# A change to a kernel

A Trainium2 kernel in raw Bass. Each change is traced through the code before it is run; then its result is given, and at the end why.

## The inputs

The reference program's inputs, by name, type and shape:

~~~text
x: float32 [8, 256, 256]
ctx_2048: float32 [8, 64, 256]
mask_Bx1xSxS2_ff0: float32 [8, 1, 256, 64]
mask_BxS2_ik0: int32 [8, 64]
L0_xattn_Wq: float32 [256, 256]
L0_xattn_bq: float32 [256]
L0_xattn_Wk: float32 [256, 64]
L0_xattn_bk: float32 [64]
L0_xattn_Wv: float32 [256, 64]
L0_xattn_bv: float32 [64]
L0_xattn_Wo: float32 [256, 256]
L0_xattn_bo: float32 [256]
L0_xattn_gamma: float32 [256]
L0_xattn_beta: float32 [256]
L1_xattn_q_w: float32 [256, 256]
L1_xattn_q_b: float32 [256]
L1_xattn_kv_w: float32 [256, 512]
L1_xattn_kv_b: float32 [512]
L1_xattn_out_w: float32 [256, 256]
L1_xattn_out_b: float32 [256]
L1_xattn_postnorm_w: float32 [256]
L1_xattn_mlp_w1: float32 [256, 1024]
L1_xattn_mlp_b1: float32 [1024]
L1_xattn_mlp_w2: float32 [1024, 256]
L1_xattn_mlp_b2: float32 [256]
L2_xattn_w_q: float32 [256, 256]
L2_xattn_w_k: float32 [256, 256]
L2_xattn_w_v: float32 [256, 256]
L2_xattn_w_o: float32 [256, 256]
L2_xattn_alpha: float32 []
L3_xattn_ln1_scale: float32 [256]
L3_xattn_ln1_offset: float32 [256]
L3_xattn_wq1: float32 [256, 2048]
L3_xattn_bq1: float32 [2048]
L3_xattn_wk1: float32 [256, 2048]
L3_xattn_bk1: float32 [2048]
L3_xattn_wv1: float32 [256, 2048]
L3_xattn_bv1: float32 [2048]
L3_xattn_wo1: float32 [2048, 256]
L3_xattn_bo1: float32 [256]
L3_xattn_bias_k1: float32 [1, 1, 16, 128]
L3_xattn_bias_v1: float32 [1, 1, 16, 128]
L3_xattn_ln2_scale: float32 [256]
L3_xattn_ln2_offset: float32 [256]
L3_xattn_wq2: float32 [256, 2048]
L3_xattn_bq2: float32 [2048]
L3_xattn_wk2: float32 [256, 2048]
L3_xattn_bk2: float32 [2048]
L3_xattn_wv2: float32 [256, 2048]
L3_xattn_bv2: float32 [2048]
L3_xattn_wo2: float32 [2048, 256]
L3_xattn_bo2: float32 [256]
L3_xattn_bias_k2: float32 [1, 1, 16, 128]
L3_xattn_bias_v2: float32 [1, 1, 16, 128]
L3_xattn_ln_mlp_scale: float32 [256]
L3_xattn_ln_mlp_offset: float32 [256]
L3_xattn_w_fc1: float32 [256, 1024]
L3_xattn_b_fc1: float32 [1024]
L3_xattn_w_fc2: float32 [1024, 256]
L3_xattn_b_fc2: float32 [256]
~~~

## The kernel

This version passes the check below. Parts that the changes do not touch are left out, as marked.

~~~python
from contextlib import ExitStack
import numpy as np
import concourse.bass as bass
from concourse import mybir
F32 = mybir.dt.float32
I32 = mybir.dt.int32
F32R = mybir.dt.float32r
F16 = mybir.dt.float16
BF16 = mybir.dt.bfloat16
ALU = mybir.AluOpType
ACT = mybir.ActivationFunctionType
X = mybir.AxisListType.X
# ... lines 13 to 19 left out
P = 128
D = 256
KT = D // P
B = 8
S = 256
SC = 64
QT_B = S // P
NQ = B * QT_B
T = B * S
C = B * SC
# ... lines 30 to 34 left out
QUADS, PIECES, UNITS = H1 // 4, 5, 2 * H1
# ... lines 36 to 39 left out
WHOLE = float(2 ** 15)
F = 1024
FT = F // P
CH = 512
NCH = T // CH
QC = CH // P
SCALE2 = float(1.0 / np.sqrt(np.float32(D)))
# ... lines 47 to 61 left out
W2 = dict(wq=(0, 512), wkT=(512, 512), wvT=(1024, 512), woT=(1536, 512))
BUN = 4 * D + 4 + H3
class Steps:
    def __init__(self, sem, name, steps):
        self.sem, self.steps, self.per, self.k = sem(name), list(steps), len(steps), 0
        assert len(set(self.steps)) == self.per, name
    def now(self, i, step):
        return (i + 1) * self.per + (self.steps.index(step) + 1)
    def prev(self, i, step):
        return i * self.per + (self.steps.index(step) + 1)
    def end(self, iterations):
        return (iterations + 1) * self.per
    def did(self, step):
        assert self.steps[self.k % self.per] == step, (step, self.steps[self.k % self.per])
        self.k += 1
        return 1
class Tally:
    def __init__(self, sem, name, per, owned):
        self.sem, self.per, self.seed = sem(name), per, per + 1
# ... lines 81 to 83 left out
    def end(self, iterations):
        return self.at(iterations, -1)
class LaterTally(Tally):
    def __init__(self, earlier, iterations, per):
        self.sem, self.per, self.seed = earlier.sem, per, earlier.end(iterations)
# ... lines 89 to 93 left out
def build(nc, io, out):
    ctx = ExitStack()
    with ctx:
        def sem(name):
            return ctx.enter_context(nc.semaphore(name))
        def sb(name, shape, dt=F32, where=ctx):
            return where.enter_context(nc.sbuf_tensor(name, shape, dt))
        ps = ctx.enter_context(nc.psum_tensor("ps", [P, 8, 512], F32))
        xr = sb("xr", [P, NQ, D])
        cT = sb("cT", [P, KT, C])
# ... lines 104 to 106 left out
        alpha = sb("alpha", [P, 1])
        ident = cst[:, 0:P]
# ... lines 109 to 119 left out
        def wt(tile, cols, name):
            a, n = cols[name]
            return tile[:, a:a + n].rearrange("p (k n) -> p k n", k=KT)
# ... lines 123 to 181 left out
        attn01.close()
        mlp1 = ExitStack()
        def mlp_tiles(m, raw_a, raw_b, where):
            part = lambda name, shape: [sb(f"{name}{m}_{c}", shape, F32R, where=where) for c in ("high", "low")]
            return dict(raw_a=raw_a, raw_b=raw_b, wa=part("wa", [P, KT, F]), wb=sb(f"wb{m}", [P, FT, 2, D], F32R, where=where),
                        h=part("hid", [P, FT, CH]), hf=[sb(f"hidf{m}_{t}", [P, CH], where=where) for t in range(2)],
# ... lines 188 to 206 stand in the diff
        v3 = sb("v3", [P, B, HP, D], where=late)
        gb3 = sb("gb3", [P, KT, H3], where=late)
# ... lines 209 to 246 left out
        ppe = Steps(sem, "prep_pe", ["k0", "v0", "v1"])
        pdv = Steps(sem, "prep_dve", ["ones", "k0", "v0", "m1", "v1"])
        ppo = Steps(sem, "prep_pool", ["ones"])
# ... lines 250 to 260 left out
        E1 = tallies("l1_pe", own_pe, k_ctx=1, q=1, k=1, v=1, scores=UNITS, max_turned=1, pieces=QUADS * PIECES, heads=QUADS,
                     heads_back=2, heads_turned=1, projected=1, normed_turned=1)
        A1 = tallies("l1_act", own_act, q=1, k=1, q_high=1, k_high=1, v=1, max_high=1, weights=QUADS * PIECES, heads=QUADS,
                     heads_turned=1, normed_turned=1, k_ctx=1, k_ctx_high=1)
        D1t = tallies("l1_dve", own_dve, maxima=UNITS, max_low=1, inverse=2, heads=2, sums=1, squares=2,
                      mean=1, normed=1)
        G1 = tallies("l1_pool", own_pool, k_ctx_rest=1, k_ctx_mid=1, k_ctx_low=1, rows=2, values_zero=2, values_ones=2, q_rest=1, k_rest=1, q_mid=1, k_mid=1, q_low=1, k_low=1, values=1,
                     mask=1, bias=1, root=1)
# ... lines 269 to 273 left out
        def mlp_counts(earlier, iterations, **names):
            return {k: LaterTally(earlier[name], 1 if name.startswith("k_ctx") else iterations, per)
                    for k, (name, per) in names.items()}
        EM = [mlp_counts(E1, B, up=("scores", FT), down=("heads", QC), turned=("heads_back", QC))]
        AM = [mlp_counts(A1, B, gelu=("weights", FT), h_high=("heads", FT), xc=("heads_turned", QC), wa_high=("q_high", 4))]
        DM = [mlp_counts(D1t, B, h_low=("maxima", FT), wa_low=("inverse", 4), wb_high=("squares", 4), x_high=("sums", 1),
                         stats=("heads", QC), mean=("mean", QC), eps=("normed", QC), normed=("max_low", QC))]
        DM[0].update(mlp_counts(G1, B, first=("k_ctx_rest", QC), rows=("k_ctx_mid", QC)))
        GM = [mlp_counts(G1, B, x_low=("q_low", 1), wb_low=("k_low", 4), root=("root", QC), xb=("bias", QC))]
        for of, steps in ((EM, dict(up=FT, down=QC, turned=QC)), (AM, dict(gelu=FT, h_high=FT, xc=QC, wa_high=4)),
                          (DM, dict(h_low=FT, wa_low=4, wb_high=4, x_high=1, stats=QC, mean=QC, eps=QC, normed=QC, first=QC, rows=QC)),
                          (GM, dict(x_low=1, wb_low=4, root=QC, xb=QC))):
# ... lines 286 to 300 stand in the diff
        GH = counting_on(G0s, ones="k_high", bias_mid="k_low", bias="values")
        E3 = tallies("attn_pe", own_pe, normed=2, scores=2, turned_a=2, turned_b=2, turned_bias=2, out=2)
        D3t = tallies("attn_dve", own_dve, stats=2, mean=2, eps=2, normed=2, bias_read=2, max=2, max_bias=2, shifted=2, shifted_bias=2,
                      sum=2, sum_bias=2, inverse=2, weight_bias=2, rows=2)
        A3 = tallies("attn_act", own_act, normed=2, weights=2, copied_a=2, copied_b=2, copied_bias=2)
# ... lines 306 to 308 left out
        def settle(eng):
            eng.nop(nofuse=True)
# ... lines 311 to 329 left out
        def slot(n):
            out = []
            for at, step in enumerate(SLOT):
                k = SLOT[:at].count(step)
                if step in "Vh":
                    quad = QUADS * n + k - 1
                    if 0 <= quad < QUADS * B:
                        out.append((step, quad // QUADS, quad % QUADS))
                elif in_range(n + OF_BATCH[step]):
                    out.append((step, n + OF_BATCH[step], k))
# ... lines 340 to 345 stand in the diff
            sp.dma_start(w0[:, :], io["w0"]).then_inc(dma_w0, 16)
            sp.dma_start(cst[:, :], io["const"]).then_inc(dma_k, 16)
            sp.dma_start(vec[:, :], io["vecs"]).then_inc(dma_k, 16)
            sp.dma_start(xT[:, :, 0:S], io["xT"][:, :, 0:S]).then_inc(dma_xT0, 16)
            sp.dma_start(w1[:, :], io["w1"]).then_inc(dma_w1, 16)
            sp.dma_start(xT[:, :, S:T], io["xT"][:, :, S:T]).then_inc(dma_xT, 16)
            sp.dma_start(xr[:, :, :], x_rows).then_inc(dma_x, 16)
            sp.dma_start(alpha[:, :], io["alpha"].partition_broadcast(P)).then_inc(dma_rowv, 16)
            sp.dma_start(row1[:, :, :], io["rows"][0:len(ROWS) - 3, :].partition_broadcast(P)).then_inc(dma_rowv, 16)
            sp.dma_start(row3[:, :, :], io["rows"][len(ROWS) - 3:, :].partition_broadcast(P)).then_inc(dma_rowv, 16)
            def wait(t, i, k=0):
                sp.wait_ge(t.sem, t.at(i, k))
                settle(sp)
# ... lines 359 to 403 left out
            for t in (E1["v"], E1["k"]):
                sp.wait_ge(t.sem, t.end(B))
            sp.dma_start(m1["raw_a"], io["m1a"]).then_inc(dma_m1, 16)
            sp.dma_start(m1["raw_b"], io["m1b"]).then_inc(dma_m1, 16)
# ... lines 408 to 413 stand in the diff
                sp.dma_start(bun[m % BUNS], io[f"heads{m // H3}"][m % H3, :, :]).then_inc(dma_bun[m % BUNS], 16)
            wait(EH["rest"], 2 * H3 - 1)
            sp.dma_start(m3["raw_a"], io["m3a"]).then_inc(dma_m3, 16)
            sp.dma_start(m3["raw_b"], io["m3b"]).then_inc(dma_m3, 16)
            for i in range(NCH):
                for t in range(QC):
                    wait(DM[1]["rows"], i, t)
                    sp.dma_start(out_rows[:, i * QC + t, :], xr[:, i * QC + t, :]).then_inc(dma_out, 16)
            sp.wait_ge(dma_out, 16 * NQ)
# ... lines 423 to 429 stand in the diff
            pe.wait_ge(dma_c, 16)
            pe.wait_ge(dma_w0, 16)
            for mt in range(KT):
                for kt in range(KT):
                    last = mm(ps[:, mt, :], wt(w0, W0, "wk")[:, kt, mt * P:(mt + 1) * P], cT[:, kt, :],
                              start=kt == 0, stop=kt == KT - 1)
            last.then_inc(ppe.sem, ppe.did("k0"))
# ... lines 437 to 445 left out
            def wait(t, i, k=0):
                pe.wait_ge(t.sem, t.at(i, k))
# ... lines 448 to 471 left out
                last.then_inc(E0["scores"].sem, 1)
# ... lines 473 to 519 left out
                    last.then_inc(E0["projected"].sem, 1)
# ... lines 521 to 556 left out
                   start=True, stop=True).then_inc(E1["scores"].sem, 1)
# ... lines 558 to 574 left out
                last.then_inc(E1["pieces"].sem, 1)
# ... lines 576 to 604 left out
                last.then_inc(E1["projected"].sem, 1)
# ... lines 606 to 609 left out
                   ).then_inc(E1["max_turned"].sem, 1)
# ... lines 611 to 620 left out
            for n in SLOTS:
                if n == -2:
                    values_ctx1()
                for move, i, k in slot(n):
# ... lines 625 to 664 left out
                    elif move == "W":
                        if in_range(n - 1):
                            wait(D1t["heads"], n - 1, 1)
                        else:
                            wait(A1["q"], n + 3)
# ... lines 670 to 674 left out
            def mlp_turn(i, t):
                wait(DM[1]["normed"], i, t)
                wait(AM[1]["xc"], i, t - 2)
                for kt in range(KT):
                    last = tr(ps[:, 6 + t % 2, kt * P:(kt + 1) * P], hnm[t % 2][:, kt * P:(kt + 1) * P], ident)
                last.then_inc(EM[1]["turned"].sem, 1)
            def mlp_up(m, w, i, f):
                wait(AM[m]["gelu"], i, f - 2)
                if f == 0:
                    wait(DM[m]["x_high"], i)
                    wait(GM[m]["x_low"], i)
                if i == 0 and f % 2 == 0:
                    wait(AM[m]["wa_high"], 0, f // 2)
                    wait(DM[m]["wa_low"], 0, f // 2)
                for n, (a, b) in enumerate(PARTS):
                    for kt in range(KT):
# ... lines 691 to 696 stand in the diff
                    wait(DM[m]["rows"], i, t - QC)
                for f in range(FT):
                    if first == 0:
                        wait(DM[m]["h_low"], i, f)
# ... lines 701 to 706 stand in the diff
                        last = mm(ps[:, 2 + t, 0:D], low, w["wb"][:, f, 0, :], start=False, stop=f == FT - 1)
                        if f == FT - 1:
                            last.then_inc(EM[m]["down"].sem, 1)
            def mlp_products(m, w):
# ... lines 711 to 713 left out
                for i in range(NCH):
                    for f in range(FT):
                        mlp_up(m, w, i, f)
                        if m and i + 1 < NCH and 2 <= f < 2 + QC:
                            mlp_turn(i + 1, f - 2)
                    for t in range(0, QC, 2):
                        mlp_down(m, w, i, t)
# ... lines 721 to 775 stand in the diff
                            wv=w[:, 2 * D:3 * D].rearrange("p (k n) -> p k n", k=KT), wo=w[:, 3 * D:4 * D],
                            bq=w[:, 4 * D + 1:4 * D + 2], bias_k=w[:, 4 * D + 3:4 * D + 4], bias_v=w[:, 4 * D + 4:BUN])
            def head_keys_values(m):
                w = head_weights(m)
                pe.wait_ge(dma_bun[m % BUNS], 16 * (m // BUNS + 1))
                wait(DH["keys"], m - 1)
                for kt in range(KT):
                    last = mm(ps[:, 0, :], w["wk"][:, kt, :], cT[:, kt, :], start=kt == 0, stop=kt == KT - 1)
                last.then_inc(EH["keys"].sem, 1)
                wait(AH["values"], m - 1)
                for kt in range(KT):
                    last = mm(ps[:, 4, :], w["wv"][:, kt, :], cT[:, kt, :], start=kt == 0, stop=kt == KT - 1)
                last.then_inc(EH["values"].sem, 1)
# ... lines 789 to 794 left out
                last.then_inc(EH["scores"].sem, 1)
# ... lines 796 to 816 left out
            def attend(a):
                def wait(t, i, k):
                    pe.wait_ge(t.sem, t.at(i, k + a * B * t.per))
# ... lines 820 to 827 left out
                def scores(i, k, first=False):
# ... lines 829 to 843 left out
                    last.then_inc(E3["scores"].sem, 1)
# ... lines 845 to 878 left out
                turn_normed(0, 2, first=True)
                scores(0, 1, first=True)
                with pe.Fori(0, B - 2) as i:
                    batch(i)
                batch(B - 2, left=4)
# ... lines 884 to 891 stand in the diff
                heads_of(a)
                for t in (DH["small"], DH["bias_values"], DH["out"], AH["out"], AH["scores"], AH["bias"], GH["bias"]):
                    pe.wait_ge(t.sem, t.end((a + 1) * H3))
                attend(a)
            pe.wait_ge(D3t["rows"].sem, attn_end(D3t["rows"], 1))
# ... lines 897 to 899 left out
        def _(act):
            def copy(o, x, bias=0.0, scale=1.0):
# ... lines 902 to 909 stand in the diff
                act.wait_ge(t.sem, t.at(i, k))
            act.dma_start(mask0[:, :, :], io["mask0"].rearrange("b o (t p) k -> p (b o t) k", p=P)).then_inc(dma_m, 16)
# ... lines 912 to 914 left out
            wait(E1["k_ctx"], 0)
            for mt in range(KT):
                last = copy(tc1[:, mt, :], ps[:, 4 + mt, :], bias=pvec("L1_bk", mt))
            last.then_inc(A1["k_ctx"].sem, 1)
            wait(A1["k_ctx"], 0)
            copy(pc1[:, 0, :, :], tc1[:, :, :]).then_inc(A1["k_ctx_high"].sem, 1)
            def weights0(i, u):
                wait(G0s["shifted"], i, u)
                exp(p0[u][:, :], p0[u][:, :]).then_inc(A0["weights"].sem, 1)
            def slot0(i, u, first=False, final=False, after=False):
                k = tail0(u, first, after)
                if not after:
                    wait(E0["heads"], i, u - 2)
                    for half, name in ((0, "a"), (1, "b")):
                        wait(E0[f"turned_{name}"], i, u)
                        last = copy(ph0[u % 2][:, 4 * half:4 * half + 4, :], ps[:, 4 + half, :].rearrange("p (k n) -> p k n", k=4),
                                    scale=WHOLE)
# ... lines 932 to 938 left out
                    last.then_inc(A0["normed_turned"].sem, 1)
# ... lines 940 to 945 left out
                    last.then_inc(A0["heads_turned"].sem, 1)
# ... lines 947 to 975 left out
                exp(pT1[quad % 2][r][:, :], ps[:, 2 + (QUADS * PIECES * i + p) % 3, :], scale=SCALE1).then_inc(A1["weights"].sem, 1)
# ... lines 977 to 998 left out
                copy(mp1[:, 0, :], ps[0:QT_B * H1, 7, 0:P]).then_inc(A1["max_high"].sem, 1)
            for t in (D0t["normed"], G0s["rows"], E0["normed_turned"]):
                act.wait_ge(t.sem, t.end(B))
            for n in SLOTS:
                for move, i, k in slot(n):
# ... lines 1004 to 1013 left out
                    elif move == "t":
                        if i:
                            wait(E1["projected"], i - 1)
# ... lines 1017 to 1021 left out
            def mlp_columns(i, t):
                wait(EM[1]["turned"], i, t)
                wait(GM[1]["x_low"], i - 1)
                for kt in range(KT):
# ... lines 1026 to 1031 stand in the diff
                    cols = slice(n * F // 4, (n + 1) * F // 4)
                    copy(w["wa"][0][:, :, cols], w["raw_a"][:, :, cols]).then_inc(AM[m]["wa_high"].sem, 1)
                if m:
                    for t in range(QC):
                        mlp_columns(0, t)
                for i in range(NCH):
                    for f in range(FT):
                        wait(EM[m]["up"], i, f)
                        wait(DM[m]["h_low"], i, f - 2)
                        nc.scalar.activation(w["hf"][f % 2][:, :], ps[:, f % 2, :], func, bias=fvec(m, f)
                                             ).then_inc(AM[m]["gelu"].sem, 1)
                        wait(EM[m]["down"], i, -1)
                        wait(AM[m]["gelu"], i, f)
# ... lines 1045 to 1069 stand in the diff
                copy(vh[m % 2][:, :], ps[:, 4, :], bias=bun[m % BUNS][:, 4 * D + 2:4 * D + 3]).then_inc(AH["values"].sem, 1)
            def head_copies(m):
                h, t = m % H3, m % 2
                cols = slice(h * SC, (h + 1) * SC)
                wait(EH["scores"], m)
                for mt in range(KT):
                    last = copy(g3[:, mt, :, cols], ps[:, 1 + mt, :].rearrange("p (b k) -> p b k", b=B))
                last.then_inc(AH["scores"].sem, 1)
                wait(EH["bias"], m)
                copy(bt3[:, :, cols], ps[0:SPLIT_ROWS[-1] + 1, 3, :].rearrange("p (b k) -> p b k", b=B)).then_inc(AH["bias"].sem, 1)
# ... lines 1080 to 1088 left out
            def attend(a):
                def wait(t, i, k):
                    act.wait_ge(t.sem, t.at(i, k + a * B * t.per))
# ... lines 1092 to 1098 left out
                def weights(i, k):
                    wait(D3t["shifted_bias"], i, k)
                    exp(p3[k % 2][:, :], p3[k % 2][:, :], scale=SCALE3).then_inc(A3["weights"].sem, 1)
# ... lines 1102 to 1119 left out
                weights(0, 0)
                weights(0, 1)
                with act.Fori(0, B - 2) as i:
                    batch(i)
                batch(B - 2, left=4)
# ... lines 1125 to 1132 stand in the diff
                heads_of(a)
                for t in (EH["rest"], DH["bias_values"], DH["bias_rest"], DH["out"], GH["bias"]):
                    act.wait_ge(t.sem, t.end((a + 1) * H3))
                attend(a)
            act.wait_ge(E3["out"].sem, attn_end(E3["out"], 1))
            act.wait_ge(D3t["rows"].sem, attn_end(D3t["rows"], 1))
            mlp_gelu(1, m3, dma_m3, ACT.Gelu)
# ... lines 1140 to 1146 stand in the diff
            def step(s, i, name, ins):
                ins.then_inc(s.sem, s.did(name))
                dve.wait_ge(s.sem, s.now(i, name))
            step(pdv, 0, "ones", v.memset(ones[:, :], 1.0))
            dve.wait_ge(dma_k, 32)
            dve.wait_ge(ppe.sem, ppe.now(0, "k0"))
# ... lines 1153 to 1182 left out
            def wait(t, i, k=0):
                dve.wait_ge(t.sem, t.at(i, k))
            def own(t, i, k, ins):
                ins.then_inc(t.sem, 1)
                dve.wait_ge(t.sem, t.at(i, k))
# ... lines 1188 to 1204 left out
                v.tensor_reduce(mx0[u][:, :], p, X, ALU.max).then_inc(D0t["maxima"].sem, 1)
# ... lines 1206 to 1271 left out
                                ).then_inc(D1t["maxima"].sem, 1)
# ... lines 1273 to 1315 left out
            def mlp_normed(i, t):
# ... lines 1317 to 1321 left out
                v.tensor_scalar(mv[:, 2:3], mv[:, 1:2], EPS3, None, ALU.add).then_inc(DM[1]["eps"].sem, 1)
                wait(GM[1]["root"], i, t)
                wait(EM[1]["turned"], i, t - 2)
                v.tensor_scalar(hnm[t % 2][:, :], rows, mv[:, 0:1], mv[:, 3:4], ALU.subtract, ALU.mult
                                ).then_inc(DM[1]["normed"].sem, 1)
            def mlp_input_high(m, w, i):
                if m:
                    wait(AM[1]["xc"], i, QC - 1)
# ... lines 1330 to 1335 stand in the diff
                    for t in range(QC):
                        mlp_normed(0, t)
                mlp_input_high(m, w, 0)
                for n in range(4):
                    cols = slice(n * F // 4, (n + 1) * F // 4)
                    wait(AM[m]["wa_high"], 0, n)
                    v.tensor_tensor(w["wa"][1][:, :, cols], w["raw_a"][:, :, cols], w["wa"][0][:, :, cols].bitcast(F32), ALU.subtract
                                    ).then_inc(DM[m]["wa_low"].sem, 1)
                for n in range(4):
                    f = slice(2 * n, 2 * n + 2)
                    v.tensor_copy(w["wb"][:, f, 0, :], w["raw_b"][:, f, :]).then_inc(DM[m]["wb_high"].sem, 1)
                for i in range(NCH):
                    for f in range(FT):
                        wait(AM[m]["h_high"], i, f)
                        v.tensor_tensor(w["h"][1][:, f, :], w["hf"][f % 2][:, :], w["h"][0][:, f, :].bitcast(F32), ALU.subtract
                                        ).then_inc(DM[m]["h_low"].sem, 1)
                        if m and i + 1 < NCH and 1 <= f < 1 + QC:
                            mlp_normed(i + 1, f - 1)
# ... lines 1354 to 1395 stand in the diff
                v.tensor_scalar(kh[m % 2][:, :], ps[:, 0, :], bun[m % BUNS][:, 4 * D:4 * D + 1], None, ALU.add
                                ).then_inc(DH["keys"].sem, 1)
            def head_copies(m):
                h, t = m % H3, m % 2
                cols = slice(h * SC, (h + 1) * SC)
                wait(AH["bias"], m)
                wait(GH["bias"], m - 2)
# ... lines 1403 to 1418 left out
            def attend(a):
                def wait(t, i, k):
                    dve.wait_ge(t.sem, t.at(i, k + a * B * t.per))
# ... lines 1422 to 1450 left out
                def inverse(i, k):
# ... lines 1452 to 1454 left out
                    own3("sum", i, k, v.tensor_reduce(sm3[t][:, :], p3[t][:, 0:KEYS3].rearrange("p (h k) -> p h k", k=SC), X, ALU.add))
# ... lines 1456 to 1461 left out
                    v.tensor_tensor(rows(i, k), ps[:, 7, 0:D], xb3[k % 2][:, :], ALU.add).then_inc(D3t["rows"].sem, 1)
# ... lines 1463 to 1483 left out
            for a in range(2):
                if a == 1:
# ... lines 1486 to 1493 stand in the diff
                    dve.wait_ge(t.sem, t.end((a + 1) * H3))
                attend(a)
            dve.wait_ge(E3["out"].sem, attn_end(E3["out"], 1))
            mlp_rows(1, m3, dma_m3)
# ... lines 1498 to 1504 stand in the diff
            pool.wait_ge(dma_k, 32)
            def root(dst, src):
                return g.tensor_tensor(dst, src, const("minus_half"), ALU.pow)
            def xq(i, t):
                return xr[:, bass.ds(2 * i + t, 1), :].rearrange("p o n -> p (o n)")
            def wait(t, i, k=0):
                pool.wait_ge(t.sem, t.at(i, k))
            def keys0(i):
                wait(E0["scores"], i, -1)
                settle(pool)
                k = kbd[:, :, bass.ds(i, 1), :].rearrange("p k o n -> p k (o n)")
                g.tensor_copy(kp0[0][:, :, :], k).then_inc(G0s["k_high"].sem, 1)
# ... lines 1517 to 1538 left out
                                  ).then_inc(G0s["values"].sem, 1)
# ... lines 1540 to 1591 left out
                g.tensor_copy(vt1[i % 2][:, 2, :, 0:D1 + 1], vc1[:, i, :, :]).then_inc(G1["values"].sem, 1)
# ... lines 1593 to 1597 left out
                alone1(G1["mask"], i, 0, g.tensor_copy(
                    ks1[i % 3][MASK_ROW:MASK_ROW + 1, :, S:KEYS1],
                    mask1[MASK_ROW:MASK_ROW + 1, i * SC:(i + 1) * SC].unsqueeze(1).broadcast_to([1, H1, SC])))
# ... lines 1601 to 1604 left out
                                ALU.add).then_inc(G1["bias"].sem, 1)
# ... lines 1606 to 1641 left out
            def mlp_low(m, w, bias):
# ... lines 1643 to 1651 left out
                for i in range(NCH):
# ... lines 1653 to 1657 left out
                    for t in range(QC):
                        wait(DM[m]["rows"], i, t - 2)
                        g.tensor_tensor(w["xb"][t % 2][:, :], xr[:, i * QC + t, :], prow(bias), ALU.add).then_inc(GM[m]["xb"].sem, 1)
            pool.wait_ge(E1["normed_turned"].sem, E1["normed_turned"].end(B))
# ... lines 1662 to 1673 stand in the diff
                low = br3[t][:, :].rearrange("p (b k) -> p b k", b=B)
                mid_row, low_row = (slice(r, r + 1) for r in SPLIT_ROWS[1:])
# ... lines 1676 to 1679 left out
                g.tensor_tensor(bt3[low_row, :, cols], low[low_row], bt3[low_row, :, cols], ALU.subtract).then_inc(GH["bias"].sem, 1)
            def attend(a):
                def wait(t, i, k):
                    pool.wait_ge(t.sem, t.at(i, k + a * B * t.per))
# ... lines 1684 to 1686 left out
                def weights(i, k):
# ... lines 1688 to 1691 left out
                                    ).then_inc(G3["weights"].sem, 1)
                def bias(i, k):
                    wait(D3t["rows"], i, k - 2)
                    settle(pool)
                    g.tensor_tensor(xb3[k % 2][:, :], xq(i, k), prow(f"bo{a + 1}"), ALU.add).then_inc(G3["bias"].sem, 1)
# ... lines 1697 to 1705 left out
                weights(0, 0)
                weights(0, 1)
                with pool.Fori(0, B - 2) as i:
                    batch(i)
                batch(B - 2, left=4)
# ... lines 1711 to 1718 stand in the diff
                g.memset(one3[:, :], 1.0)
                g.memset(ones3[:, :], 0.0).then_inc(GH["ones"].sem, 1)
# ... lines 1721 to 1730 left out
            pool.wait_ge(D3t["rows"].sem, attn_end(D3t["rows"], 1))
            mlp_low(1, m3, "b_fc2")
def kernel(**inputs):
# ... lines 1734 to 1743 left out
    rows = np.arange(P)
    const = np.concatenate([
        np.eye(P, dtype=f), (rows[:, None] // D0 % 4 == np.arange(4)).astype(f),
        (rows[:, None] // D1 % 2 == np.arange(2)).astype(f), (rows[:, None] // HALF == np.arange(2)).astype(f),
        np.full((P, 1), -0.5, f)], 1)
    kv, kvb = a["L1_xattn_kv_w"].reshape(D, D, 2), a["L1_xattn_kv_b"].reshape(D, 2)
# ... lines 1750 to 1782 left out
        "w2": np.concatenate([tiles(a["L2_xattn_w_q"]), tiles(a["L2_xattn_w_k"].T), tiles(a["L2_xattn_w_v"].T),
                              tiles(a["L2_xattn_w_o"].T)], 1),
# ... lines 1785 to 1795 left out
~~~

## The check

Each version is built for the chip and then run in the instruction-level simulator with its race detector on. The run must end, and the outputs must be finite and agree with the reference within bounds. A version can fail by a data race, a semaphore race, a deadlock, NaN or inf, wrong values, a read of memory that it has not written, or a refusal by the build. The simulator fills memory that was never written with NaN and refuses most reads of bytes that still belong to an earlier tile.

## Change 1, to the kernel above

~~~diff
--- before.py
+++ after.py
@@ -188,19 +188,16 @@
                         x=[part(f"xp{t}_", [P, KT, CH]) for t in range(2)],
                         xb=[sb(f"xbm{m}_{t}", [P, D], where=where) for t in range(2)])
         m1 = mlp_tiles(1, xT[:, 0, :].rearrange("p (k f) -> p k f", k=KT), xT[:, 1, :].rearrange("p (f d) -> p f d", f=FT), mlp1)
+        k2 = sb("k2", [P, KT, B, SC], where=mlp1)
+        v2 = sb("v2", [SC, B, D], where=mlp1)
+        x2T = [sb(f"x2T{t}", [P, KT, P], where=mlp1) for t in range(2)]
+        p2 = [sb(f"p2_{t}", [P, SC], where=mlp1) for t in range(2)]
+        pT2 = [sb(f"pT2_{t}", [SC, P], where=mlp1) for t in range(2)]
+        sm2 = [sb(f"sm2_{t}", [P, 4], where=mlp1) for t in range(2)]
         w2 = sb("w2", [P, 2048], where=mlp1)
+        t2 = sb("t2", [P, KT, C], where=mlp1)
         mlp1.close()
         early.close()
-        l2 = ExitStack()
-        k2 = sb("k2", [P, KT, B, SC], where=l2)
-        v2 = sb("v2", [SC, B, D], where=l2)
-        t2 = sb("t2", [P, 2, KT, C], where=l2)
-        x2 = [sb(f"x2_{t}", [P, D], where=l2) for t in range(2)]
-        x2T = [sb(f"x2T{t}", [P, KT, P], where=l2) for t in range(2)]
-        p2 = [sb(f"p2_{t}", [P, SC], where=l2) for t in range(2)]
-        pT2 = [sb(f"pT2_{t}", [SC, P], where=l2) for t in range(2)]
-        sm2 = [sb(f"sm2_{t}", [P, 4], where=l2) for t in range(2)]
-        l2.close()
         upto2.close()
         late = ExitStack()
         g3 = sb("g3", [P, KT, B, KEYS3], where=late)
@@ -286,15 +283,12 @@
             turns = lambda k: 1 if k in ("wa_high", "wa_low", "wb_high", "wb_low") else NCH
             of.append({k: LaterTally(of[0][k], turns(k) if k not in ("turned", "xc", "stats", "mean", "eps", "normed", "root") else 0, per)
                        for k, per in steps.items()})
-        pe2p = Steps(sem, "l2_prep_pe", ["k", "kq", "v", "vo"])
-        dv2p = Steps(sem, "l2_prep_dve", ["k", "kq", "v", "vo"])
-        two = lambda *names: [n % t for n in names for t in range(2)]
-        e2 = Steps(sem, "l2_pe", two("xt%d", "s%d", "pt%d", "o%d"))
-        a2 = Steps(sem, "l2_act", two("xt%d", "exp%d", "pt%d"))
-        d2 = Steps(sem, "l2_dve", [n % t for t in range(2) for n in ("m%d", "max%d")]
-                   + [n % t for t in range(2) for n in ("s%d", "sum%d")] + two("y%d"))
+        E2 = mlp_counts(E1, B, keys=("q", 1), keys_q=("k", 1), values=("v", 1), values_out=("max_turned", 2), turned=("pieces", 1),
+                        scores=("heads_turned", 1), weights_turned=("projected", 1), out=("normed_turned", 1))
+        A2 = mlp_counts(A1, B, keys=("q", 1), keys_q=("k", 1), values=("k_high", 1), values_out=("v", 2), turned=("max_high", 1),
+                        weights=("normed_turned", 1), weights_turned=("k_ctx_high", 1))
+        D2 = mlp_counts(G1, B, maxima=("q_rest", 1), shift=("k_rest", 1), sum=("q_mid", 1), inverse=("k_mid", 1), rows=("mask", 1))
         vbz = [sem(f"bias_values_zero{a}") for a in range(2)]
-        g2 = Steps(sem, "l2_pool", two("x%d"))
         EH = counting_on(E0, keys="q", values="scores", scores="turned_a", bias="turned_b", out="heads", rest="projected")
         DH = counting_on(D0t, keys="q", bias_rest="q_high", out="q_low", small="masked", bias_values="maxima")
         AH = counting_on(A0, values="weights", scores="high", bias="heads_turned", out="normed_turned")
@@ -340,6 +334,16 @@
             return out
         def in_range(i):
             return 0 <= i < B
+        PREP2 = {0: "Kk", 3: "Qq", 6: "Vv", 9: "Ww", 12: "Ww"}
+        TILE2 = {0: "Xx", 2: "Sm", 3: "es", 5: "Tc", 7: "Oy"}
+        def step2(i, h):
+            if i == 0:
+                return [(move, h // 12) for move in PREP2.get(h, "")]
+            out = []
+            for t in reversed(range(QC)):
+                out += [(move, (i - 1) * QC + t) for move in TILE2.get(h - 2 * t, "")]
+            return out
+        STEPS2 = 16
         @block.sync
         def _(sp):
             sp.dma_start(cT[:, :, :], io["ctxT"]).then_inc(dma_c, 16)
@@ -408,6 +412,8 @@
             for t in (E1["normed_turned"], D1t["normed"], A1["normed_turned"]):
                 sp.wait_ge(t.sem, t.end(B))
             sp.dma_start(w2[:, :], io["w2"]).then_inc(dma_w2, 16)
+            sp.wait_ge(A2["values_out"].sem, A2["values_out"].end(1))
+            settle(sp)
             for m in range(2 * H3):
                 if m >= BUNS:
                     wait(EH["rest"], m - BUNS)
@@ -423,7 +429,7 @@
         @block.tensor
         def _(pe):
             mm, tr = nc.tensor.matmul, nc.tensor.transpose
-            for s in [ppe, pe2p, e2]:
+            for s in [ppe]:
                 pe.sem_inc(s.sem, s.per)
             for s in own_pe:
                 pe.sem_inc(s.sem, s.seed)
@@ -691,6 +697,55 @@
                         last = mm(ps[:, f % 2, :], w["wa"][a][:, kt, f * P:(f + 1) * P], w["x"][i % 2][b][:, kt, :],
                                   start=n == 0 and kt == 0, stop=n == len(PARTS) - 1 and kt == KT - 1)
                 last.then_inc(EM[m]["up"].sem, 1)
+            def move2(move, k):
+                if move == "K" or move == "V":
+                    if move == "K":
+                        pe.wait_ge(dma_w2, 16)
+                    else:
+                        wait(A2["keys_q"], 0)
+                    for mt in range(KT):
+                        for kt in range(KT):
+                            last = mm(ps[:, 6 + mt, :], wt(w2, W2, "wkT" if move == "K" else "wvT")[:, kt, mt * P:(mt + 1) * P], cT[:, kt, :],
+                                      start=kt == 0, stop=kt == KT - 1)
+                    last.then_inc(E2["keys" if move == "K" else "values"].sem, 1)
+                elif move == "Q":
+                    wait(A2["keys"], 0)
+                    for mt in range(KT):
+                        for kt in range(KT):
+                            last = mm(ps[:, 6 + mt, :], wt(w2, W2, "wq")[:, kt, mt * P:(mt + 1) * P], t2[:, kt, :],
+                                      start=kt == 0, stop=kt == KT - 1)
+                    last.then_inc(E2["keys_q"].sem, 1)
+                elif move == "W":
+                    wait(A2["values"], 0)
+                    wait(A2["values_out"], 0, k - 1)
+                    for b in range(4 * k, 4 * k + 4):
+                        for kt in range(KT):
+                            last = mm(ps[0:SC, 6 + b // 2 % 2, (b % 2) * D:(b % 2 + 1) * D], t2[:, kt, b * SC:(b + 1) * SC],
+                                      wt(w2, W2, "woT")[:, kt, :], start=kt == 0, stop=kt == KT - 1)
+                    last.then_inc(E2["values_out"].sem, 1)
+                elif move == "X":
+                    wait(DM[0]["rows"], k // QC, k % QC)
+                    wait(A2["turned"], k - 2)
+                    if k == 0:
+                        wait(A2["values_out"], 0, 1)
+                    for kt in range(KT):
+                        last = tr(ps[:, 6, k % 2 * D + kt * P:k % 2 * D + (kt + 1) * P], xr[:, k, kt * P:(kt + 1) * P], ident)
+                    last.then_inc(E2["turned"].sem, 1)
+                elif move == "S":
+                    wait(A2["turned"], k)
+                    wait(A2["weights"], k - 2)
+                    for kt in range(KT):
+                        last = mm(ps[:, 7, D + k % 2 * SC:D + (k % 2 + 1) * SC], x2T[k % 2][:, kt, :], k2[:, kt, k // QT_B, :],
+                                  start=kt == 0, stop=kt == KT - 1)
+                    last.then_inc(E2["scores"].sem, 1)
+                elif move == "T":
+                    wait(A2["weights"], k)
+                    wait(A2["weights_turned"], k - 1)
+                    tr(ps[0:SC, 7, D + P:D + 2 * P], p2[k % 2][:, :], ident).then_inc(E2["weights_turned"].sem, 1)
+                elif move == "O":
+                    wait(A2["weights_turned"], k)
+                    wait(D2["rows"], k - 1)
+                    mm(ps[:, 7, 0:D], pT2[k % 2][:, :], v2[:, k // QT_B, :], start=True, stop=True).then_inc(E2["out"].sem, 1)
             def mlp_down(m, w, i, first):
                 tiles = (first, first + 1)
                 for t in tiles:
@@ -701,6 +756,9 @@
                     if i == 0 and first == 0 and f % 2 == 0:
                         wait(DM[m]["wb_high"], 0, f // 2)
                         wait(GM[m]["wb_low"], 0, f // 2)
+                    if m == 0:
+                        for move, k in step2(i, FT * (first // 2) + f):
+                            move2(move, k)
                     for t in tiles:
                         high, low = (h[:, f, t * P:(t + 1) * P] for h in w["h"])
                         mm(ps[:, 2 + t, :], high, w["wb"][:, f, :, :].rearrange("p c d -> p (c d)"), start=f == 0, stop=False)
@@ -721,55 +779,9 @@
             pe.wait_ge(A1["normed_turned"].sem, A1["normed_turned"].end(B))
             pe.wait_ge(D1t["normed"].sem, D1t["normed"].end(B))
             mlp_products(0, m1)
-            pe.wait_ge(dma_w2, 16)
-            pe.wait_ge(DM[0]["rows"].sem, DM[0]["rows"].end(NCH))
-            pe.wait_ge(AM[0]["gelu"].sem, AM[0]["gelu"].end(NCH))
-            for k, name in ((0, "wkT"), (1, "wvT")):
-                for mt in range(KT):
-                    for kt in range(KT):
-                        last = mm(ps[:, 2 * k + mt, :], wt(w2, W2, name)[:, kt, mt * P:(mt + 1) * P], cT[:, kt, :],
-                                  start=kt == 0, stop=kt == KT - 1)
-                if k == 0:
-                    last.then_inc(pe2p.sem, pe2p.did("k"))
-                    pe.wait_ge(dv2p.sem, dv2p.now(0, "k"))
-                    for mt in range(KT):
-                        for kt in range(KT):
-                            last = mm(ps[:, 4 + mt, :], wt(w2, W2, "wq")[:, kt, mt * P:(mt + 1) * P], t2[:, 0, kt, :],
-                                      start=kt == 0, stop=kt == KT - 1)
-                    last.then_inc(pe2p.sem, pe2p.did("kq"))
-            last.then_inc(pe2p.sem, pe2p.did("v"))
-            pe.wait_ge(dv2p.sem, dv2p.now(0, "v"))
-            for b in range(B):
-                for kt in range(KT):
-                    last = mm(ps[0:SC, 4 + b // 2, (b % 2) * D:(b % 2 + 1) * D], t2[:, 1, kt, b * SC:(b + 1) * SC],
-                              wt(w2, W2, "woT")[:, kt, :], start=kt == 0, stop=kt == KT - 1)
-            last.then_inc(pe2p.sem, pe2p.did("vo"))
-            pe.wait_ge(dv2p.sem, dv2p.now(0, "vo"))
-            with pe.Fori(0, B) as i:
-                for t in range(2):
-                    pe.wait_ge(g2.sem, g2.now(i, f"x{t}"))
-                    pe.wait_ge(a2.sem, a2.prev(i, f"xt{t}"))
-                    for kt in range(KT):
-                        last = tr(ps[:, t, kt * P:(kt + 1) * P], x2[t][:, kt * P:(kt + 1) * P], ident)
-                    last.then_inc(e2.sem, e2.did(f"xt{t}"))
-                for t in range(2):
-                    pe.wait_ge(a2.sem, a2.now(i, f"xt{t}"))
-                    pe.wait_ge(a2.sem, a2.prev(i, f"exp{t}"))
-                    for kt in range(KT):
-                        last = mm(ps[:, 2 + t, 0:SC], x2T[t][:, kt, :], k2[:, kt, bass.ds(i, 1), :],
-                                  start=kt == 0, stop=kt == KT - 1)
-                    last.then_inc(e2.sem, e2.did(f"s{t}"))
-                for t in range(2):
-                    pe.wait_ge(a2.sem, a2.now(i, f"exp{t}"))
-                    pe.wait_ge(a2.sem, a2.prev(i, f"pt{t}"))
-                    settle(pe)
-                    tr(ps[0:SC, 4 + t, 0:P], p2[t][:, :], ident).then_inc(e2.sem, e2.did(f"pt{t}"))
-                for t in range(2):
-                    pe.wait_ge(a2.sem, a2.now(i, f"pt{t}"))
-                    pe.wait_ge(d2.sem, d2.prev(i, f"y{t}"))
-                    settle(pe)
-                    mm(ps[:, 6 + t, 0:D], pT2[t][:, :], v2[:, bass.ds(i, 1), :], start=True,
-                       stop=True).then_inc(e2.sem, e2.did(f"o{t}"))
+            for h in range(STEPS2):
+                for move, k in step2(NCH, h):
+                    move2(move, k)
             def head_weights(m):
                 w = bun[m % BUNS]
                 return dict(wk=w[:, 0:D].rearrange("p (k n) -> p k n", k=KT), wqT=w[:, D:2 * D],
@@ -884,8 +896,10 @@
                 batch(B - 1, left=2)
             for a in range(2):
                 if a == 0:
-                    pe.wait_ge(d2.sem, d2.end(B))
-                    pe.wait_ge(a2.sem, a2.end(B))
+                    for t in (DM[0]["rows"], AM[0]["gelu"]):
+                        pe.wait_ge(t.sem, t.end(NCH))
+                    for t in (D2["rows"], A2["weights_turned"]):
+                        pe.wait_ge(t.sem, t.end(NQ))
                 else:
                     pe.wait_ge(D3t["rows"].sem, attn_end(D3t["rows"], 0))
                     pe.wait_ge(A3["copied_bias"].sem, attn_end(A3["copied_bias"], 0))
@@ -902,8 +916,6 @@
                 return nc.scalar.activation(o, x, ACT.Identity, bias=bias, scale=scale)
             def exp(o, x, bias=0.0, scale=1.0):
                 return nc.scalar.activation(o, x, ACT.Exp, bias=bias, scale=scale)
-            for s in [a2]:
-                act.sem_inc(s.sem, s.per)
             for s in own_act:
                 act.sem_inc(s.sem, s.seed)
             def wait(t, i, k=0):
@@ -1026,6 +1038,37 @@
                     last = copy(xc3[:, kt, t * P:(t + 1) * P], ps[:, 6 + t % 2, kt * P:(kt + 1) * P],
                                 pvec("lnm_o", kt), pvec("lnm_s", kt))
                 last.then_inc(AM[1]["xc"].sem, 1)
+            def move2(move, k):
+                if move in "kv":
+                    step = "keys" if move == "k" else "values"
+                    wait(E2[step], 0)
+                    for mt in range(KT):
+                        last = copy(t2[:, mt, :], ps[:, 6 + mt, :])
+                    last.then_inc(A2[step].sem, 1)
+                elif move == "q":
+                    wait(E2["keys_q"], 0)
+                    for mt in range(KT):
+                        last = copy(k2[:, mt, :, :], ps[:, 6 + mt, :].rearrange("p (b k) -> p b k", b=B))
+                    last.then_inc(A2["keys_q"].sem, 1)
+                elif move == "w":
+                    wait(E2["values_out"], 0, k)
+                    copy(v2[:, 4 * k:4 * k + 4, :].rearrange("p b n -> p (b n)"), ps[0:SC, 6:8, :].rearrange("p k n -> p (k n)"),
+                         scale=alpha[0:SC, :]).then_inc(A2["values_out"].sem, 1)
+                elif move == "x":
+                    wait(E2["turned"], k)
+                    wait(E2["scores"], k - 2)
+                    copy(x2T[k % 2][:, :, :], ps[:, 6, k % 2 * D:(k % 2 + 1) * D].rearrange("p (k n) -> p k n", k=KT)
+                         ).then_inc(A2["turned"].sem, 1)
+                elif move == "e":
+                    wait(D2["shift"], k)
+                    wait(E2["weights_turned"], k - 2)
+                    wait(D2["sum"], k - 2)
+                    exp(p2[k % 2][:, :], ps[:, 7, D + k % 2 * SC:D + (k % 2 + 1) * SC], bias=sm2[k % 2][:, 0:1], scale=SCALE2
+                        ).then_inc(A2["weights"].sem, 1)
+                elif move == "c":
+                    wait(E2["weights_turned"], k)
+                    wait(E2["out"], k - 2)
+                    copy(pT2[k % 2][:, :], ps[0:SC, 7, D + P:D + 2 * P]).then_inc(A2["weights_turned"].sem, 1)
             def mlp_gelu(m, w, loaded, func):
                 act.wait_ge(loaded, 32)
                 for n in range(4):
@@ -1045,25 +1088,15 @@
                         copy(w["h"][0][:, f, :], w["hf"][f % 2][:, :]).then_inc(AM[m]["h_high"].sem, 1)
                         if m and i + 1 < NCH and 2 <= f < 2 + QC:
                             mlp_columns(i + 1, f - 2)
+                    for h in range(0 if m else STEPS2):
+                        for move, k in step2(i, h):
+                            move2(move, k)
             act.wait_ge(E1["normed_turned"].sem, E1["normed_turned"].end(B))
             act.wait_ge(D1t["normed"].sem, D1t["normed"].end(B))
             mlp_gelu(0, m1, dma_m1, ACT.Gelu_apprx_tanh)
-            act.wait_ge(dv2p.sem, dv2p.now(0, "vo"))
-            with act.Fori(0, B) as i:
-                for t in range(2):
-                    act.wait_ge(e2.sem, e2.now(i, f"xt{t}"))
-                    act.wait_ge(e2.sem, e2.prev(i, f"s{t}"))
-                    copy(x2T[t][:, :, :], ps[:, t, 0:D].rearrange("p (k n) -> p k n", k=KT)
-                         ).then_inc(a2.sem, a2.did(f"xt{t}"))
-                for t in range(2):
-                    act.wait_ge(d2.sem, d2.now(i, f"max{t}"))
-                    act.wait_ge(d2.sem, d2.prev(i, f"sum{t}"))
-                    act.wait_ge(e2.sem, e2.prev(i, f"pt{t}"))
-                    exp(p2[t][:, :], ps[:, 2 + t, 0:SC], bias=sm2[t][:, 0:1], scale=SCALE2).then_inc(a2.sem, a2.did(f"exp{t}"))
-                for t in range(2):
-                    act.wait_ge(e2.sem, e2.now(i, f"pt{t}"))
-                    act.wait_ge(e2.sem, e2.prev(i, f"o{t}"))
-                    copy(pT2[t][:, :], ps[0:SC, 4 + t, 0:P]).then_inc(a2.sem, a2.did(f"pt{t}"))
+            for h in range(STEPS2):
+                for move, k in step2(NCH, h):
+                    move2(move, k)
             def head_values(m):
                 wait(EH["values"], m)
                 wait(EH["out"], m - 2)
@@ -1125,8 +1158,10 @@
                 batch(B - 1, left=2)
             for a in range(2):
                 if a == 0:
-                    act.wait_ge(e2.sem, e2.end(B))
-                    act.wait_ge(d2.sem, d2.end(B))
+                    for t in (DM[0]["rows"], EM[0]["down"]):
+                        act.wait_ge(t.sem, t.end(NCH))
+                    for t in (E2["out"], D2["rows"]):
+                        act.wait_ge(t.sem, t.end(NQ))
                 else:
                     act.wait_ge(E3["out"].sem, attn_end(E3["out"], 0))
                     act.wait_ge(D3t["rows"].sem, attn_end(D3t["rows"], 0))
@@ -1140,7 +1175,7 @@
         @block.vector
         def _(dve):
             v = nc.vector
-            for s in [pdv, dv2p, d2]:
+            for s in [pdv]:
                 dve.sem_inc(s.sem, s.per)
             for s in own_dve:
                 dve.sem_inc(s.sem, s.seed)
@@ -1330,6 +1365,22 @@
                 wait(EM[m]["up"], i - 1, -1)
                 x = xc3[:, :, :] if m else nT[:, :, i * CH:(i + 1) * CH]
                 v.tensor_copy(w["x"][i % 2][0][:, :, :], x).then_inc(DM[m]["x_high"].sem, 1)
+            def move2(move, k):
+                sm = sm2[k % 2]
+                if move == "m":
+                    wait(E2["scores"], k)
+                    wait(A2["weights"], k - 2)
+                    wait(D2["rows"], k - 2)
+                    own(D2["maxima"], k, 0, v.tensor_reduce(sm[:, 3:4], ps[:, 7, D + k % 2 * SC:D + (k % 2 + 1) * SC], X, ALU.max, negate=True))
+                    v.tensor_scalar(sm[:, 0:1], sm[:, 3:4], SCALE2, None, ALU.mult).then_inc(D2["shift"].sem, 1)
+                elif move == "s":
+                    wait(A2["weights"], k)
+                    own(D2["sum"], k, 0, v.tensor_reduce(sm[:, 1:2], p2[k % 2][:, :], X, ALU.add))
+                    v.reciprocal(sm[:, 2:3], sm[:, 1:2]).then_inc(D2["inverse"].sem, 1)
+                elif move == "y":
+                    wait(E2["out"], k)
+                    wait(D2["inverse"], k)
+                    v.scalar_tensor_tensor(xr[:, k, :], ps[:, 7, 0:D], sm[:, 2:3], xr[:, k, :], ALU.mult, ALU.add).then_inc(D2["rows"].sem, 1)
             def mlp_rows(m, w, loaded):
                 dve.wait_ge(loaded, 32)
                 if m:
@@ -1354,42 +1405,18 @@
                     if i + 1 < NCH:
                         mlp_input_high(m, w, i + 1)
                     for t in range(QC):
+                        for h in range(0 if m or t % 2 else STEPS2 // 2):
+                            for move, k in step2(i, STEPS2 // 2 * (t // 2) + h):
+                                move2(move, k)
                         rows = xr[:, i * QC + t, :]
                         wait(EM[m]["down"], i, t)
                         wait(GM[m]["xb"], i, t)
                         own(DM[m]["first"], i, t, v.tensor_tensor(rows, ps[:, 2 + t, 0:D], w["xb"][t % 2][:, :], ALU.add))
                         v.tensor_tensor(rows, ps[:, 2 + t, D:2 * D], rows, ALU.add).then_inc(DM[m]["rows"].sem, 1)
             mlp_rows(0, m1, dma_m1)
-            dve.wait_ge(pe2p.sem, pe2p.now(0, "k"))
-            for mt in range(KT):
-                last = v.tensor_copy(t2[:, 0, mt, :], ps[:, mt, :])
-            last.then_inc(dv2p.sem, dv2p.did("k"))
-            dve.wait_ge(pe2p.sem, pe2p.now(0, "kq"))
-            for mt in range(KT):
-                last = v.tensor_copy(k2[:, mt, :, :], ps[:, 4 + mt, :].rearrange("p (b k) -> p b k", b=B))
-            last.then_inc(dv2p.sem, dv2p.did("kq"))
-            dve.wait_ge(pe2p.sem, pe2p.now(0, "v"))
-            for mt in range(KT):
-                last = v.tensor_copy(t2[:, 1, mt, :], ps[:, 2 + mt, :])
-            last.then_inc(dv2p.sem, dv2p.did("v"))
-            dve.wait_ge(pe2p.sem, pe2p.now(0, "vo"))
-            v.tensor_scalar(v2[:, :, :].rearrange("p b n -> p (b n)"), ps[0:SC, 4:8, :].rearrange("p k n -> p (k n)"),
-                            alpha[0:SC, :], None, ALU.mult).then_inc(dv2p.sem, dv2p.did("vo"))
-            with dve.Fori(0, B) as i:
-                for t in range(2):
-                    dve.wait_ge(e2.sem, e2.now(i, f"s{t}"))
-                    dve.wait_ge(a2.sem, a2.prev(i, f"exp{t}"))
-                    dve.wait_ge(d2.sem, d2.prev(i, f"y{t}"))
-                    step(d2, i, f"m{t}", v.tensor_reduce(sm2[t][:, 3:4], ps[:, 2 + t, 0:SC], X, ALU.max, negate=True))
-                    v.tensor_scalar(sm2[t][:, 0:1], sm2[t][:, 3:4], SCALE2, None, ALU.mult).then_inc(d2.sem, d2.did(f"max{t}"))
-                for t in range(2):
-                    dve.wait_ge(a2.sem, a2.now(i, f"exp{t}"))
-                    step(d2, i, f"s{t}", v.tensor_reduce(sm2[t][:, 1:2], p2[t][:, :], X, ALU.add))
-                    step(d2, i, f"sum{t}", v.reciprocal(sm2[t][:, 2:3], sm2[t][:, 1:2]))
-                for t in range(2):
-                    dve.wait_ge(e2.sem, e2.now(i, f"o{t}"))
-                    xq = xr[:, bass.ds(2 * i + t, 1), :].rearrange("p o n -> p (o n)")
-                    v.scalar_tensor_tensor(xq, ps[:, 6 + t, 0:D], sm2[t][:, 2:3], xq, ALU.mult, ALU.add).then_inc(d2.sem, d2.did(f"y{t}"))
+            for h in range(STEPS2):
+                for move, k in step2(NCH, h):
+                    move2(move, k)
             def head_keys(m):
                 wait(EH["keys"], m)
                 wait(EH["bias"], m - 2)
@@ -1486,8 +1513,9 @@
                     dve.wait_ge(E3["out"].sem, attn_end(E3["out"], 0))
                     dve.wait_ge(A3["copied_bias"].sem, attn_end(A3["copied_bias"], 0))
                 else:
-                    dve.wait_ge(e2.sem, e2.end(B))
-                    dve.wait_ge(a2.sem, a2.end(B))
+                    dve.wait_ge(AM[0]["h_high"].sem, AM[0]["h_high"].end(NCH))
+                    for t in (E2["out"], A2["weights_turned"]):
+                        dve.wait_ge(t.sem, t.end(NQ))
                 dve.wait_ge(vbz[a], 1)
                 heads_of(a)
                 for t in (EH["rest"], AH["values"], AH["scores"], AH["bias"], AH["out"], GH["bias"]):
@@ -1498,7 +1526,7 @@
         @block.gpsimd
         def _(pool):
             g = nc.gpsimd
-            for s in [ppo, g2]:
+            for s in [ppo]:
                 pool.sem_inc(s.sem, s.per)
             for s in own_pool:
                 pool.sem_inc(s.sem, s.seed)
@@ -1662,12 +1690,6 @@
             pool.wait_ge(D1t["normed"].sem, D1t["normed"].end(B))
             pool.wait_ge(A1["normed_turned"].sem, A1["normed_turned"].end(B))
             mlp_low(0, m1, "L1_b2")
-            pool.wait_ge(DM[0]["rows"].sem, DM[0]["rows"].end(NCH))
-            with pool.Fori(0, B) as i:
-                for t in range(2):
-                    pool.wait_ge(e2.sem, e2.prev(i, f"xt{t}"))
-                    settle(pool)
-                    g.tensor_copy(x2[t][:, :], xq(i, t)).then_inc(g2.sem, g2.did(f"x{t}"))
             def bias_parts(m):
                 h, t = m % H3, m % 2
                 cols = slice(h * SC, (h + 1) * SC)
@@ -1711,8 +1733,9 @@
                 batch(B - 1, left=2)
             for a in range(2):
                 if a == 0:
-                    pool.wait_ge(e2.sem, e2.end(B))
-                    pool.wait_ge(d2.sem, d2.end(B))
+                    pool.wait_ge(DM[0]["rows"].sem, DM[0]["rows"].end(NCH))
+                    for t in (E2["out"], D2["rows"]):
+                        pool.wait_ge(t.sem, t.end(NQ))
                 else:
                     pool.wait_ge(E3["out"].sem, attn_end(E3["out"], 0))
                     pool.wait_ge(D3t["rows"].sem, attn_end(D3t["rows"], 0))
~~~

### Trace

**Step 1, the diff in order.**
- Tiles: `k2, v2, x2T, p2, pT2, sm2` move into `mlp1` before `w2`, with one `t2` [P, KT, C] after it; the `l2` stack and `x2` go.
- Counters: `pe2p, dv2p, e2, a2, d2, g2` go; `E2, A2, D2` are later tallies on semaphores of `E1, A1, G1`.
- Schedule: `PREP2`, `TILE2`, `step2`, `STEPS2 = 16`.
- SP: waits for `A2["values_out"].end(1)` before the bundle DMAs.
- PE: `move2` on banks 6 and 7, called in `mlp_down` for m == 0 at h = 0..15 and after the MLP; the old loop goes.
- ACT: `move2` for k, q, v, w, x, e, c, after each chunk's gelu loop and once after the MLP.
- DVE: `move2` for m, s, y, eight values of h before t = 0 and eight before t = 2 of the rows loop, and once after.
- Pool: the copy into `x2` goes.
- All engines: the waits before `heads_of(0)` are replaced.

**Step 2, the preparation chunk.** For i == 0 `step2` gives K at h=0, Q at 3, V at 6, W0 at 9, W1 at 12 (`h // 12` gives 0,0,0,0,1). K writes banks 6 and 7; the MLP uses banks 0, 1 and 2..5. Q waits `A2["keys"]`, so both banks are read before reuse; V waits `A2["keys_q"]`. ACT's v overwrites `t2` after `E2["values"]`, which PE increments after Q, and PE matmuls complete in program order. W0 puts b=0,1 in bank 6 and b=2,3 in bank 7, W1 repeats after `wait(A2["values_out"], 0, k - 1)`. ACT's w reads `ps[0:SC, 6:8, :]` as four blocks of 256, matching `v2[:, 4k:4k+4, :]`. Indices and order agree.

**Step 3, can chunk 0 stall?** ACT reaches its steps after eight gelus. PE issues all eight ups before `mlp_down`, so ACT gets there. PE's Q at f=3 waits for ACT's k, which waits only for K. DVE has no m, s or y for i == 0. PE's second down of chunk 0 waits for rows of a chunk before 0, already met. Chunk 0 ends.

**Step 4, memory lifetimes.** The bundles are the only late tiles written early. `sp.wait_ge(A2["values_out"].sem, ...)` comes after the last PE read of `w2` and `t2`, so an overlap with those is ordered. The allocation of `bun` is in left-out lines, so an overlap with `k2` or `v2` cannot be tested here. `alpha` is now read on ACT; its `dma_rowv` wait is not printed for ACT. Neither point is counted as a fault.

**Step 5, what a count means.** `def end(self, iterations): return self.at(iterations, -1)`. For the one-per-iteration tally `D2["rows"]`, `end(NQ)` must mean 16 increments, and `at(16, -1)` gives it only if `at(i, k)` is seed + i·per + k + 1. Hence `wait(D2["rows"], 0)` needs one increment above the seed, `wait(D2["rows"], -1)` none. `own(D2["maxima"], k, 0, ...)`, which increments and then waits for `at(k, 0)`, fits this reading.

**Step 6, DVE in chunk 1.** `TILE2 = {0: "Xx", 2: "Sm", 3: "es", 5: "Tc", 7: "Oy"}`, tile t shifted by 2t, larger t first. With i=1, k=t:
- h=2: m0. h=3: s0. h=4: m1. h=5: s1.
- h=6: t=2 has offset 2, so m2.
- h=7: t=2 has offset 3, s2; t=0 has offset 7, y0.

All of h=0..7 runs before the rows of t=0, in this order on one queue.

m0: waits scores 0, weights -2, rows -2; the last two are met. m1: rows -1, met. m2 runs

`wait(E2["scores"], k)`, `wait(A2["weights"], k - 2)`, `wait(D2["rows"], k - 2)`

with k=2, so the third is `wait(D2["rows"], 0)`, seed + 1.

**Step 7, who increments `D2["rows"]`?** Is there an increment before h=6? The printed increment is in y: `v.scalar_tensor_tensor(xr[:, k, :], ...).then_inc(D2["rows"].sem, 1)`. Tile 0's y stands at h=7, after m2 in the same stream. The semaphore was Pool's `G1["mask"]`; its B increments in layer 1 make up the seed (`mask=1`, `LaterTally(earlier[name], iterations, per)` with B), so none is over. `DM[0]["rows"]` is on `k_ctx_mid`, a different semaphore. DVE therefore waits at h=6 for an instruction that it would issue at h=7. The Trainium skill's PSUM page calls the VectorE queue strict FIFO, and the wait belongs to DVE's own program, so y0 cannot pass it.

**Step 8, do others stall with it?** PE issues S2 at h=6 (turned 2 and weights 0 met), then at h=7 T1 and O0. X, S, T, O of the first tiles need nothing beyond m1 and s1, which DVE did. ACT reaches e2 at h=7 and waits `D2["shift"]`, 2, which m2 would give. c1 stands behind e2, so T2 and O1 cannot follow. DVE never reaches rows (1,0). The final waits for `D2["rows"].end(NQ)` on PE, ACT and Pool never open. The cycle is DVE on itself, independent of timing.

**Step 9, the shared PSUM banks.** At h=2 X1 comes before S0 on PE and waits only for `A2["turned"]` at -1, so PE may write bank 6 columns 256..511 while ACT's x0 reads columns 0..255 of the same bank. In bank 7, S1 can be written while DVE's m0 or ACT's e0 reads. The byte ranges are disjoint. The skill's PSUM page says that two engines in one bank and quadrant collide at disjoint columns too. So on the chip this is a real hazard; whether the check reports it depends on timing and on whether its detector counts whole banks, and it would arise slightly before the stall.

**Step 10, the rest.** `x2T` waits scores k-2, `p2` waits weights_turned k-2 and sum k-2, `pT2` waits out k-2, and the O columns wait rows k-1: each reuse is covered. In bank 7 each accumulation group is issued without another between its matmuls, so `start=True` clears no open group. The increments of `E2["out"]` on `E1["normed_turned"]` come after `DM[0]["rows"]`, which needs Pool's `xb`, so Pool's older wait has passed.

**Step 11, weighing.** The self-wait of DVE at m2 is certain on every schedule. The bank sharing of step 9 is possible and met earlier in time, but on disjoint bytes. The forecast is a hang: DVE stands at tile 2's maximum, waiting for tile 0's row update that its own stream holds one step later.

Verdict before the run: it deadlocks (chance of passing: 4 in 100).

### Result

The version failed with a data race.

~~~text
PsumBankConflict: PSUM bank conflict (core 0): Activation READ(ps) and the earlier PE WRITE(ps) both use PSUM bank 6, partitions 0-31, and nothing orders them: the earlier instruction is PE instruction #3608 and engine Activation is only synchronized with PE instructions through #3598.
Prior Instruction I-3666 :  PE Matmult out=[dt.float32@ps_set+3456:[[4096, 128], [1, 128]]] in=[dt.float32@cst_set:[[137, 128], [1, 128]], dt.float32@xr_set+384:[[4096, 128], [1, 128]]] start_tensor_calc=True stop_tensor_calc=True is_transpose=True tile_size=(128, 128) tile_position=(0, 0)  update:S[l1_pe_pieces]++1
Current Instruction I-7472 : ACT Activation wait:S[l1_pe_heads_turned]>=9 out=[dt.float32@x2T0_set:[[256, 128], [1, 256]]] in=[dt.float32@ps_set+3072:[[4096, 128], [1, 256]], 0, 1, 0] func=ActivationFunctionType.Identity  update:S[l1_act_max_high]++1
~~~

## Trying a fix

Step 9: PE #3666's X1 writes bank 6 while ACT's x0 reads it; ACT is synchronized only through #3598. Bank 7 repeats the slip. Each PE write must await the preceding write's readers. Step 7's self-wait is mended too, with `s` moved after the older `y`.

~~~diff
--- before.py
+++ after.py
@@ -336,5 +336,5 @@
             return 0 <= i < B
         PREP2 = {0: "Kk", 3: "Qq", 6: "Vv", 9: "Ww", 12: "Ww"}
-        TILE2 = {0: "Xx", 2: "Sm", 3: "es", 5: "Tc", 7: "Oy"}
+        TILE2 = {0: "Xx", 2: "Sm", 3: "e", 4: "s", 5: "Tc", 7: "Oy"}
         def step2(i, h):
             if i == 0:
@@ -726,5 +726,5 @@
                 elif move == "X":
                     wait(DM[0]["rows"], k // QC, k % QC)
-                    wait(A2["turned"], k - 2)
+                    wait(A2["turned"], k - 1)
                     if k == 0:
                         wait(A2["values_out"], 0, 1)
@@ -734,5 +734,7 @@
                 elif move == "S":
                     wait(A2["turned"], k)
-                    wait(A2["weights"], k - 2)
+                    wait(A2["weights"], k - 1)
+                    wait(A2["weights_turned"], k - 2)
+                    wait(D2["rows"], k - (3 if k % QC else 1))
                     for kt in range(KT):
                         last = mm(ps[:, 7, D + k % 2 * SC:D + (k % 2 + 1) * SC], x2T[k % 2][:, kt, :], k2[:, kt, k // QT_B, :],
@@ -740,9 +742,10 @@
                     last.then_inc(E2["scores"].sem, 1)
                 elif move == "T":
-                    wait(A2["weights"], k)
+                    wait(A2["weights"], k + (k % QC < QC - 1))
                     wait(A2["weights_turned"], k - 1)
+                    wait(D2["rows"], k - 2)
                     tr(ps[0:SC, 7, D + P:D + 2 * P], p2[k % 2][:, :], ident).then_inc(E2["weights_turned"].sem, 1)
                 elif move == "O":
-                    wait(A2["weights_turned"], k)
+                    wait(A2["weights_turned"], k + (k % QC < QC - 1))
                     wait(D2["rows"], k - 1)
                     mm(ps[:, 7, 0:D], pT2[k % 2][:, :], v2[:, k // QT_B, :], start=True, stop=True).then_inc(E2["out"].sem, 1)
@@ -1371,9 +1374,9 @@
                     wait(E2["scores"], k)
                     wait(A2["weights"], k - 2)
-                    wait(D2["rows"], k - 2)
                     own(D2["maxima"], k, 0, v.tensor_reduce(sm[:, 3:4], ps[:, 7, D + k % 2 * SC:D + (k % 2 + 1) * SC], X, ALU.max, negate=True))
                     v.tensor_scalar(sm[:, 0:1], sm[:, 3:4], SCALE2, None, ALU.mult).then_inc(D2["shift"].sem, 1)
                 elif move == "s":
                     wait(A2["weights"], k)
+                    wait(D2["rows"], k - 2)
                     own(D2["sum"], k, 0, v.tensor_reduce(sm[:, 1:2], p2[k % 2][:, :], X, ALU.add))
                     v.reciprocal(sm[:, 2:3], sm[:, 1:2]).then_inc(D2["inverse"].sem, 1)
~~~

Bank 7's writes run S0, S1, T0, S2, T1, O0, S3, T2, O1, T3, O2, O3; every new wait names readers of the preceding write, issued at the same or an earlier h. Maxima no longer wait for a later `y`, and `s` at offset 4 follows the `y` that reads column 2. No tile grows. The remaining risk is a hidden overlap of `bun` with `k2` or `v2`, whose allocation is left out. A pass is likelier than not. Chance of passing: 77 in 100.

The patched version passed the check.

The pass confirms that the bank 6 and 7 accesses are now ordered and that DVE no longer stands at m2; the patched version was not run on a chip. It cures both faults and gives up the overlap of X1 with x0 and of bank 7's writes with earlier reads. "every new wait names readers" is false: the `D2["rows"]` wait in `s` guards column 2 of `sm2`. "PE #3666" mixes two numberings: the message names that write I-3666 and counts it as PE instruction #3608, and the #3598 beside it belongs to that count. No hunk was tested alone.

## Why change 1 failed

The deciding rule is the check's own: unordered accesses of two engines to one PSUM bank on one 32-partition range fail, disjoint bytes or not. The Trainium skill's PSUM page agrees, and a chip would be harmed when the accesses overlap: it measured error 1004 and wrong reads for a TensorE write with a ScalarE read, disjoint columns included.

Before the change each t had its own bank: `ps[:, t, ...]`, `ps[:, 2 + t, ...]`, `ps[0:SC, 4 + t, ...]` and `ps[:, 6 + t, ...]`.

The second fault has its own rule: where an engine waits for an increment that only its own stream makes, the increment must stand before the wait. Removing the wait in `m` is safe, since `m` writes columns 3 and 0 of `sm2` and `y` reads column 2. That column is written by `s`, so the row wait belongs there, and `s` has to stand after the older `y`: s2 at h=8, y0 at h=7.

The trace in hindsight. Step 9 found the exact pair, X1 against x0, but left open "whether its detector counts whole banks" and said that a report "depends on timing". Step 11 then ranked it below the hang as "possible", "on disjoint bytes". No wait orders the pair on any schedule. Step 9's "waits only for `A2["turned"]` at -1" leaves out X1's wait for `DM[0]["rows"]` at (0, 1), which does not order X1 after x0 either. The result shows that the check counts a PSUM bank conflict as a data race, which its statement does not spell out. X1 at h=2 also comes before m2 at h=6, so the conflict is met first, as step 9 itself noted.

The hang of steps 6 to 8 stands on the printed lines, but no run showed it: the conflict stopped the first run. The patched version has neither fault.

Step 10 covers `x2T`, `p2` and `pT2` but leaves out column 2 of `sm2`. In the failing version s2 precedes y0 at h=7, and only the wait on which m2 hangs kept s2 from overwriting the inverse that y0 reads. Deleting that wait alone would have traded the hang for another fault, s2 standing before y0 and writing the inverse that y0 reads.

To carry over. When several buffers share one PSUM bank in the same 32-partition quadrant, check that each engine's accesses there are ordered against every other engine's. For a double buffer in two halves of one bank, in the same quadrant, the next tile's TensorE write must be ordered against the other engine's read of the previous tile, here by waiting for it. Disjoint columns do not replace that order, and a conflict unordered by the waits should rank above a later hang.
